# A change to a kernel

A Trainium2 kernel in raw Bass. Each change is traced through the code before it is run; then its result is given, and at the end why.

## The inputs

The reference program's inputs, by name, type and shape:

~~~text
x: float32 [16, 256, 256]
ctx_1024: float32 [16, 77, 256]
L0_attn_w_qkv: float32 [768, 256]
L0_attn_w_out: float32 [256, 256]
L0_attn_b_out: float32 [256]
L0_xattn_Wq: float32 [256, 256]
L0_xattn_bq: float32 [256]
L0_xattn_Wk: float32 [256, 256]
L0_xattn_bk: float32 [256]
L0_xattn_Wv: float32 [256, 256]
L0_xattn_bv: float32 [256]
L0_ffn_ln1_weight: float32 [256]
L0_ffn_ln1_bias: float32 [256]
L0_ffn_ln2_weight: float32 [256]
L0_ffn_ln2_bias: float32 [256]
L0_ffn_qkv_weight: float32 [384, 256]
L0_ffn_proj_weight: float32 [256, 256]
L0_ffn_router_weight: float32 [8, 256]
L0_ffn_moe_w1: float32 [8, 256, 512]
L0_ffn_moe_w2: float32 [8, 512, 256]
~~~

## The kernel

This version passes the check below. Parts that the changes do not touch are left out, as marked.

~~~python
from contextlib import ExitStack
import numpy as np
import concourse.bass as bass
from concourse import mybir
F32 = mybir.dt.float32
F32R = mybir.dt.float32r
BF16 = mybir.dt.bfloat16
I32 = mybir.dt.int32
U32 = mybir.dt.uint32
ALU = mybir.AluOpType
ACT = mybir.ActivationFunctionType
AX = mybir.AxisListType.X
P = 128
B, N, D = 16, 256, 256
TOKENS = B * N
C = D // P
# ... lines 17 to 21 left out
NI = 4
SENDS = 3
GROUPS = TOKENS // P // NI
# ... lines 25 to 33 stand in the diff
BIG = 3.4028234663852886e38
class Steps:
    def __init__(self, eng, sem):
        self.eng, self.sem, self.base, self.n = eng, sem, 0, 0
    def mark(self, ins):
        ins.then_inc(self.sem, 1)
        self.n += 1
        return self.base + self.n
    def need(self, value):
        self.eng.wait_ge(self.sem, value)
    def need_apart(self, value):
        wait_apart(self.eng, self.sem, value)
    def chain(self, ins):
        self.need(self.mark(ins))
# ... lines 48 to 53 left out
        self.base, self.n = entry + count * per, 0
def wait(eng, sem, value):
    if not isinstance(value, int) or value > 0:
        eng.wait_ge(sem, value)
def wait_apart(eng, sem, value):
    eng.wait_ge(sem, value)
    eng.nop(nofuse=True)
def bcast(ap, shape):
    return ap.to_broadcast(shape)
class Batch:
    def __init__(self, turn, par):
        self.turn, self.par, self.n = turn, par, turn * 2 + par
# ... lines 66 to 68 left out
    def there(self):
        return not isinstance(self.n, int) or 0 <= self.n < B
def upto(n):
    return min(n, B) if isinstance(n, int) else n
class Memory:
    def __init__(self, nc, stack, prefix):
        self.nc, self.stack, self.prefix = nc, stack, prefix
    def sb(self, name, shape, dt=F32):
        return self.stack.enter_context(self.nc.sbuf_tensor(f"{self.prefix}_{name}", shape, dt))
    def ps(self, name, shape):
        return self.stack.enter_context(self.nc.psum_tensor(f"{self.prefix}_{name}", shape, F32))
    def sem(self, name):
        return self.stack.enter_context(self.nc.semaphore(f"{self.prefix}_{name}"))
def split_products(nc, out, pairs, start=True, stop=True):
    for i, ((a_hi, a_lo), (b_hi, b_lo)) in enumerate(pairs):
        nc.tensor.matmul(out, a_hi, b_hi, start=(start and i == 0), stop=False)
        nc.tensor.matmul(out, a_hi, b_lo, start=False, stop=False)
        ins = nc.tensor.matmul(out, a_lo, b_hi, start=False, stop=(stop and i == len(pairs) - 1))
    return ins
# ... lines 88 to 93 left out
        ins = nc.vector.bn_aggr(mv[:, t, :], stats[:, t, :])
# ... lines 95 to 97 left out
def context_keys(nc, mem_all, dram, const, kept):
    KEYS = B * CTX
    PIECES = 4
    CH = KEYS // PIECES
    SPLIT_AFTER, X_AFTER = 6, 8
    qk, k_bias = kept["qk"], kept["k_bias"]
    with ExitStack() as stack:
# ... lines 105 to 124 left out
        def out_of(o, ch):
            cols = slice(ch * CH, (ch + 1) * CH)
# ... lines 127 to 149 left out
                nc.gpsimd.tensor_tensor(kept["x_lo"][0][:, :, :], kept["x_t"][0][:, :, :], kept["x_hi"][0][:, :, :].bitcast(F32),
                                        ALU.subtract).then_inc(kept["x_split"], 1)
# ... lines 152 to 230 left out
        resid, x2_out = keep["resid"], keep["x2_out"]
        x_t = kept["x_t"]
        x_hi, x_lo, x_high, x_split = (kept[n] for n in ("x_hi", "x_lo", "x_high", "x_split"))
# ... lines 234 to 346 left out
                def root(which, turns):
                    wait_apart(pool, var_ready[which], turns)
                    nc.gpsimd.tensor_scalar(var[which][:, :], mv[which][:, :, 1], EPS, None, ALU.add).then_inc(var_done[which], 1)
                    pool.wait_ge(var_done[which], turns)
                    nc.gpsimd.tensor_tensor(rstd[which][:, :], var[which][:, :], const["minus_half"][:, 0:T], ALU.pow)\
                      .then_inc(rstd_ready[which], 1)
# ... lines 353 to 645 left out
                        ins = nc.tensor.transpose(p_p[0:CTX, t * P:(t + 1) * P], prob[:, t, :], const["identity"][:, :])
# ... lines 647 to 693 left out
        self.banks = banks
# ... lines 695 to 702 left out
        bank, turn = self.turn(*what)
        wait(pe, self.free[bank], turn)
        return self.banks[bank], self.full[bank]
    def wait_full(self, eng, *what):
        bank, turn = self.turn(*what)
        eng.wait_ge(self.full[bank], turn + 1)
    def read(self, eng, *what):
        self.wait_full(eng, *what)
        bank, _ = self.turn(*what)
        return self.banks[bank], self.free[bank]
    def wait_read(self, eng, *what):
        bank, turn = self.turn(*what)
        eng.wait_ge(self.free[bank], turn + 1)
class Region:
    def __init__(self, nc, start, kbytes):
        self.nc, self.start, self.end = nc, start, start + kbytes * 1024
    def place(self, name, kbyte, shape, dt=F32):
        offset = self.start + int(kbyte * 1024)
        assert offset + 4 * int(np.prod(shape[1:])) <= self.end
        return self.nc.alloc_sbuf_tensor_at(f"region_{name}", shape, dt, offset=offset)
def part(words, at, *dims):
    size = int(np.prod(dims))
    names = [f"d{i}" for i in range(len(dims))]
    return words[:, at:at + size].rearrange(f"p ({' '.join(names)}) -> p {' '.join(names)}", **dict(zip(names, dims)))
class ExpertWeights:
    def __init__(self, nc, m, keep, w1_hi, w2_hi):
        self.nc, self.keep = nc, keep
        self.high = {"w1": w1_hi, "w2": w2_hi}
        self.low = {n: keep[n][:, :, :].bitcast(F32R) for n in ("w1", "w2")}
        self.per = {"w1": C, "w2": K4}
        self.high_made = {n: m.sem(f"{n}_high") for n in ("w1", "w2")}
        self.split = {n: m.sem(f"{n}_split") for n in ("w1", "w2")}
    def make_high(self, name, e):
        rows = slice(e * self.per[name], (e + 1) * self.per[name])
        self.nc.scalar.activation(self.high[name][:, rows, :], self.keep[name][:, rows, :], ACT.Copy).then_inc(self.high_made[name], 1)
    def make_low(self, dve, name, e):
        dve.wait_ge(self.high_made[name], e + 1)
        rows = slice(e * self.per[name], (e + 1) * self.per[name])
        self.nc.vector.tensor_tensor(self.low[name][:, rows, :], self.keep[name][:, rows, :],
                                     self.high[name][:, rows, :].bitcast(F32), ALU.subtract).then_inc(self.split[name], 1)
def second_half(nc, dram, const, keep):
    with ExitStack() as stack:
        m = Memory(nc, stack, "half")
        place = Region(nc, REGION_START, REGION_KB).place
        keep["place"] = place
        keep["banks"] = [m.ps(f"bank{i}", [P, 512]) for i in range(8)]
        weights = ExpertWeights(nc, m, keep, place("w1_hi", 0, [P, E * C, F], F32R), place("w2_hi", 32, [P, E * K4, D], F32R))
# ... lines 750 to 753 left out
        with nc.Block() as block:
# ... lines 755 to 768 left out
                moe["vector"](dve)
            @block.tensor
# ... lines 771 to 779 stand in the diff
def batch_axis_attention(nc, m, dram, const, keep, weights, early):
    BLK = P // B
    HALF = P // 2
    w_qkv, w_proj, w_router, ln1_w, ln1_b, ln2_w, ln2_b = (
        keep[n] for n in ("w_qkv2", "w_proj", "w_router", "ln1_w", "ln1_b", "ln2_w", "ln2_b"))
# ... lines 785 to 788 left out
    place = keep["place"]
# ... lines 790 to 809 left out
    place = m.sb("place", [P, NI, E])
    masked = m.sb("masked", [P, NI, 2, E])
# ... lines 812 to 818 stand in the diff
    def there(g):
# ... lines 820 to 826 stand in the diff
    p_r = keep["banks"][7]
    names = ("pool_const h_var h_rstd xh1_ready k_ready v_turned shift_done exp_done prob_ready "
             "h_ready keep_done xh2_ready logits_mm shifted_ready gates_exp picked_ready place_mm slots_ready "
             "pool_step dve_step").split()
    s = {n: m.sem(n) for n in names}
    keep["keep_done"] = s["keep_done"]
    def gpsimd_program(pool):
        done = s["pool_const"]
        nc.gpsimd.iota(experts[:, :], [[1, E]], base=0, channel_multiplier=0,
                       allow_small_or_imprecise_dtypes=True).then_inc(done, 1)
        nc.gpsimd.iota(segments[:, :], [[SEGMENT, E]], base=0, channel_multiplier=0,
                       allow_small_or_imprecise_dtypes=True).then_inc(done, 1)
# ... lines 839 to 854 stand in the diff
            steps.chain(nc.gpsimd.tensor_scalar(var[:, :], mv_h[:, :, 1], EPS, None, ALU.add))
            wait(pool, s["xh2_ready"], g)
# ... lines 857 to 865 stand in the diff
                rows = resid[:, g * NI + 2 * i:g * NI + 2 * i + 2, 0:D]
# ... lines 867 to 882 stand in the diff
        act.wait_ge(keep["experts_in"], 32 * B)
        for e in early[:2]:
            weights.make_high("w1", e)
        for par in range(2):
            act.wait_ge(x2_out[par], B // 2 * T * 16)
        def first_rows(g):
            if g >= 1:
                for c in range(C):
                    bank_of.wait_full(act, "x", g - 1, c)
            for u in range(NI):
                rows = resid[:, g * NI + u, :]
# ... lines 894 to 997 left out
        steps = Steps(dve, s["dve_step"])
# ... lines 999 to 1106 left out
        for par in range(2):
# ... lines 1108 to 1138 left out
    def tensor_program(pe):
# ... lines 1140 to 1165 left out
        def scores(g):
# ... lines 1167 to 1172 left out
            for b2 in range(BLK // 2):
                for ip in range(2):
                    cols = slice((b2 * 2 + ip) * HALF, (b2 * 2 + ip + 1) * HALF)
                    for x in range(2):
                        for i, (bank, full) in enumerate(fills):
                            half = slice(HALF * i, HALF * (i + 1))
# ... lines 1179 to 1200 left out
        def outputs(g):
# ... lines 1202 to 1205 left out
            for b in range(BLK):
                for i in range(2):
                    for y, (bank, full) in enumerate(fills):
                        half = slice(HALF * y, HALF * (y + 1))
# ... lines 1210 to 1214 left out
        def attended(g):
# ... lines 1216 to 1218 left out
            for y in range(2):
                for r in range(REP):
                    for i, (bank, full) in enumerate(fills):
                        half = slice(HALF * i, HALF * (i + 1))
# ... lines 1223 to 1274 left out
def experts(nc, m, dram, const, keep, weights):
    count, experts, segments, one_e, tile_no = (keep[n] for n in ("count", "experts", "segments", "one_e", "tile_no"))
    n_tiles, up_to, before = m.sb("n_tiles", [P, E]), m.sb("up_to", [P, E]), m.sb("before", [P, E])
    tail_row, tail_i = m.sb("tail_row", [P, E]), m.sb("tail_i", [P, E], I32)
# ... lines 1279 to 1311 stand in the diff
    WIDEST = 4
    TURNS = [(0, 2), (2, 2)] + [(first, WIDEST) for first in range(4, TILES - 4, WIDEST)] + [(TILES - 4, 2), (TILES - 2, 2)]
    SHARED = 4
    FULL = TILES * (E - 1) // E
    y_first = [place(f"y_first{i}", 32 * i, [P, FULL, D]) for i in range(2)]
    y_last = w1[:, 0:4, :].rearrange("p (i a) (b d) -> p i (a b) d", i=2, d=D)
    def y_rows(i, first, wide):
        assert first >= FULL or first + wide <= FULL
        return y_first[i][:, first:first + wide, :] if first < FULL else y_last[:, i, first - FULL:first - FULL + wide, :]
    out_rows = w2[:, :, :]
    en_stats, en_mv = ([part(en_small, first + i * WIDEST * k, WIDEST, k) for i in range(2)]
                       for first, k in ((0, 6), (12 * WIDEST, 2)))
    en_var, en_rstd, en_shift = ([part(en_small, (n + i) * WIDEST, WIDEST) for i in range(2)] for n in (16, 18, 20))
    var_ready, var_done, rstd_ready, shift_ready, out_ready, sum_mm, sum_read = (
        m.sem(n) for n in ("var_ready", "var_done", "rstd_ready", "shift_ready", "out_ready", "sum_mm", "sum_read"))
    SETS = len(keep["banks"]) // 2
    y_in = [m.sem(f"y_in{j}") for j in range(len(TURNS))]
    out_stored = m.sem("out_stored")
    def store(eng, j):
        tiles = slice(TURNS[j][0], sum(TURNS[j]))
        eng.wait_ge(out_ready, j + 1)
        eng.dma_start(dram["out_group"][:, tiles, :], out_rows[:, tiles, :]).then_inc(out_stored, 16)
    def end_sync(sp):
        sp.wait_ge(s["table_ready"], 2)
        landed = [sp.alloc_register(f"landed{par}") for par in range(2)]
        for par in range(2):
# ... lines 1338 to 1340 left out
        for par in range(2):
            sp.wait_ge(ym_out[par], landed[par])
        for j, (first, wide) in enumerate(TURNS):
            for k in range(2):
                sp.dma_start(y_rows(k, first, wide), dram["results_of"][k][:, first:first + wide, :])\
                  .then_inc(y_in[j], 16)
# ... lines 1347 to 1353 stand in the diff
        return TURNS[j][0] + 2 * h, 2
# ... lines 1355 to 1365 stand in the diff
            ins.then_inc(sum_mm, 1)
            if j + 2 < len(TURNS):
                residual(pe, j + 2)
    def end_pool(pool):
        for j, (first, wide) in enumerate(TURNS):
# ... lines 1371 to 1379 left out
    def end_vector(dve, steps):
        V = nc.vector
        def move_mean(j):
            par, wide = j % 2, TURNS[j][1]
# ... lines 1384 to 1388 left out
        for j, (first, wide) in enumerate(TURNS):
            par = j % 2
            rows, more = (y_rows(i, first, wide) for i in range(2))
            dve.wait_ge(y_in[j], 32)
            dve.wait_ge(sum_mm, j + 1)
            for h in range(wide // 2):
                tiles = slice(2 * h, 2 * h + 2)
# ... lines 1396 to 1405 left out
        for j, (first, wide) in enumerate(TURNS):
# ... lines 1407 to 1424 left out
    def plain_repeat(eng):
        def repeat(count):
            with eng.Fori(0, count) as j:
                yield j
        return repeat
# ... lines 1430 to 1448 stand in the diff
            load(j * 2 + 2, 0)
            load(j * 2 + 3, 1)
        load(LAST, 0)
# ... lines 1452 to 1466 stand in the diff
        store_tails(act, E // 2, E)
# ... lines 1468 to 1507 stand in the diff
            steps.chain(V.tensor_tensor(tail_row[:, :], count[:, :], segments[:, :], ALU.add))
            V.tensor_copy(tail_i[:, :], tail_row[:, :]).then_inc(s["tails_ready"], 1)
            wide_shape = [P, MOE_TILES, E]
# ... lines 1511 to 1514 left out
            steps.chain(V.tensor_tensor(hot_t[:, :, :], bcast(expert_f[:, :].unsqueeze(2), wide_shape),
                                        bcast(experts[:, :].unsqueeze(1), wide_shape), ALU.is_equal))
            for table, out in ((before, skip_f), (count, own_f)):
# ... lines 1518 to 1524 stand in the diff
            V.tensor_copy(first_i[:, :], row_at[:, :]).then_inc(s["table_ready"], 1)
        def results_of_real_tiles():
            real = up_to[:, E - 1:E]
            steps.chain(V.tensor_copy(half_i[:, :], real))
# ... lines 1529 to 1535 stand in the diff
        for e in range(1, E // 2):
# ... lines 1537 to 1574 stand in the diff
                split_x(i, i)
            for e in range(E // 2, E):
# ... lines 1577 to 1596 stand in the diff
    def tensor_program(pe):
# ... lines 1598 to 1628 stand in the diff
            pe.reg_load(expert_reg[par], expert_i[0:1, bass.ds(t, 1)])
        def expert_of(par):
            return pe.snap(expert_reg[par], min_val=0, max_val=E - 1)
        def first(turn, t, par):
            turn_x(0, 0, 0)
# ... lines 1634 to 1659 stand in the diff
    return {"sync": sync_program, "gpsimd": gpsimd_program, "scalar": scalar_program, "vector": vector_program, "tensor": tensor_program}
def constants(nc, m, dram):
    const = {
        "identity": m.sb("identity", [P, P]),
        "head_mask": m.sb("head_mask", [P, 8]),
        "minus_half": m.sb("minus_half", [P, NI]),
        "prefix": m.sb("prefix", [P, P], BF16),
        "ones": m.sb("ones", [P, P], BF16),
# ... lines 1668 to 1674 stand in the diff
    identity, head_mask, prefix = const["identity"], const["head_mask"], const["prefix"]
    step, dve_step = m.sem("const_step"), m.sem("const_dve_step")
    def on_gpsimd(pool):
        nc.gpsimd.memset(identity[:, :], 0.0).then_inc(step, 1)
        nc.gpsimd.memset(head_mask[:, :], 1.0).then_inc(step, 1)
        nc.gpsimd.memset(const["minus_half"][:, :], -0.5).then_inc(step, 1)
        nc.gpsimd.memset(prefix[:, :], 1.0).then_inc(step, 1)
        nc.gpsimd.memset(const["ones"][:, :], 1.0).then_inc(step, 1)
        nc.gpsimd.iota(row_i[:, :], [[0, 1]], base=0, channel_multiplier=1).then_inc(step, 1)
# ... lines 1684 to 1686 left out
        nc.gpsimd.affine_select(out=identity[:, :], in_=identity[:, :], compare_op=ALU.not_equal,
                                fill=1.0, base=0, pattern=[[-1, P]], channel_multiplier=1).then_inc(step, 1)
        nc.gpsimd.affine_select(out=head_mask[:, :], in_=head_mask[:, :], compare_op=ALU.is_ge,
                                fill=0.0, base=0, pattern=[[-HD, 8]], channel_multiplier=1).then_inc(step, 1)
        nc.gpsimd.affine_select(out=prefix[:, :], in_=prefix[:, :], compare_op=ALU.is_gt, fill=0.0, base=0,
                                pattern=[[1, P]], channel_multiplier=-1).then_inc(step, 1)
        pool.wait_ge(step, 10)
        nc.gpsimd.affine_select(out=head_mask[:, :], in_=head_mask[:, :], compare_op=ALU.is_ge,
                                fill=0.0, base=HD - 1, pattern=[[HD, 8]], channel_multiplier=-1).then_inc(step, 1)
        pool.wait_ge(step, 11)
    def on_vector(dve):
        steps = Steps(dve, dve_step)
# ... lines 1699 to 1701 left out
        steps.chain(nc.vector.tensor_scalar(limit[:, :], col_f[:, :], row_f[:, 0:1], None, ALU.is_le))
        steps.chain(nc.vector.tensor_scalar(limit[:, :], limit[:, :], -1.0, -LOW, ALU.add, ALU.mult))
# ... lines 1704 to 1711 stand in the diff
    return const
def decoder_kernel(nc, dram):
    with ExitStack() as stack:
        m = Memory(nc, stack, "all")
        def scratch(name, shape):
            return nc.dram_tensor(name, shape, F32, kind="Internal").ap()
        rows = "(t p) d -> p t d"
        dram = dict(dram)
        dram["x_rows"] = dram["x"].rearrange(rows, p=P)
# ... lines 1721 to 1727 stand in the diff
        const = constants(nc, m, dram)
        keep = {"resid": m.sb("resid", [P, TILES, D + 1]), "x2_out": [m.sem(f"x2_out{i}") for i in range(2)],
                "w1": m.sb("w1", [P, E * C, F]), "w2": m.sb("w2", [P, E * K4, D]), "experts_in": m.sem("experts_in"),
                "w_qkv2": m.sb("w_qkv2", [P, C, (REP + 2) * KV * HD]),
                "w_proj": m.sb("w_proj", [P, REP, D]), "w_router": m.sb("w_router", [P, C, E]), "weights_in": m.sem("weights_in")}
        keep |= {name: m.sb(name, [P, C]) for name in ("ln1_w", "ln1_b", "ln2_w", "ln2_b")}
        with ExitStack() as attention_stack:
            n = Memory(nc, attention_stack, "shared")
            kept = {"w_qkv_hi": n.sb("w_qkv_hi", [P, C, 3 * D], F32R), "w_qkv_lo": n.sb("w_qkv_lo", [P, C, 3 * D], F32R),
                    "w_out_hi": n.sb("w_out_hi", [P, C, D], F32R), "w_out_lo": n.sb("w_out_lo", [P, C, D], F32R),
                    "w_v": n.sb("w_v", [P, C, D]),
                    "x_t": [n.sb(f"x_t{i}", [P, C, N]) for i in range(2)], "x_t_in": [n.sem(f"x_t_in{i}") for i in range(2)],
                    "b_out": n.sb("b_out", [P, D]), "b_v": n.sb("b_v", [P, D]), "qk": n.sb("qk", [P, C, B * CTX]),
                    "k_bias": n.sb("k_bias", [P, B * CTX]), "weights_in": n.sem("weights_in"),
                    "x_hi": [n.sb(f"x_hi{i}", [P, C, N], F32R) for i in range(2)],
                    "x_lo": [n.sb(f"x_lo{i}", [P, C, N], F32R) for i in range(2)],
                    "x_high": n.sem("x_high"), "x_split": n.sem("x_split")}
            context_keys(nc, m, dram, const, kept)
            two_attentions(nc, m, dram, const, kept, keep)
        keep |= {
            "xh2": [m.sb(f"xh2{i}", [P, NI, ROW]) for i in range(SENDS)],
            "slot_u": [m.sb(f"slot_u{i}", [P, NI, 2], U32) for i in range(SENDS)],
            "count": m.sb("count", [P, E]),
            "experts": m.sb("experts", [P, E]),
# ... lines 1752 to 1758 stand in the diff
def kernel(x, ctx_1024, L0_attn_w_qkv, L0_attn_w_out, L0_attn_b_out, L0_xattn_Wq, L0_xattn_bq, L0_xattn_Wk, L0_xattn_bk,
           L0_xattn_Wv, L0_xattn_bv, L0_ffn_ln1_weight, L0_ffn_ln1_bias, L0_ffn_ln2_weight, L0_ffn_ln2_bias,
# ... lines 1761 to 1797 left out
    dram = {
        name: nc.dram_tensor(f"in_{name}_dram", a.shape, mybir.dt.from_np(a.dtype), kind="ExternalInput").ap()
        for name, a in arrays.items()
    }
    dram["out"] = nc.dram_tensor("out_0_dram", (TOKENS, D), F32, kind="ExternalOutput").ap()
# ... lines 1803 to 1805 left out
~~~

## The check

Each version is built for the chip and then run in the instruction-level simulator with its race detector on. The run must end, and the outputs must be finite and agree with the reference within bounds. A version can fail by a data race, a semaphore race, a deadlock, NaN or inf, wrong values, a read of memory that it has not written, or a refusal by the build. The simulator fills memory that was never written with NaN and refuses most reads of bytes that still belong to an earlier tile.

## Change 1, to the kernel above

~~~diff
--- before.py
+++ after.py
@@ -25,9 +25,11 @@
 TILES = TOKENS // P
 E, F = 8, 512
 K4 = F // P
-SEGMENT = TOKENS + P
+PAIR = 2
+WIDE = PAIR * P
+SEGMENT = TOKENS + WIDE
 ROW = D + 5
-MOE_TILES = 2 * TOKENS // P + E - 1
+MOE_TILES = 2 * TOKENS // WIDE + E - 1
 REGION_START, REGION_KB = 143328, 84
 EPS = 1e-5
 LOW = -1e38
@@ -771,9 +773,9 @@
             def _(pe):
                 attention["tensor"](pe)
                 moe["tensor"](pe)
-def send_rows(nc, dram, keep, g, tiles):
-    for u in tiles:
-        for k in range(2):
+def send_rows(nc, dram, keep, g, numbers):
+    for number in numbers:
+        for u, k in (divmod(number, 2),):
             nc.gpsimd.indirect_dma_start(
                 out=dram["dispatched"], out_offset=bass.IndirectOffsetOnAxis(ap=keep["slot_u"][g % SENDS][:, u, k:k + 1], axis=0),
                 in_=keep["xh2"][g % SENDS][:, u, :], in_offset=None).then_inc(keep["scattered"][g % SENDS], 16)
@@ -812,7 +814,7 @@
     hot = m.sb("hot", [P, NI, 2, E])
     slot = m.sb("slot", [P, NI, 2])
     tokens = m.sb("tokens", [P, TILES])
-    tail_no = m.sb("tail_no", [P, 1])
+    tail_no = m.sb("tail_no", [P, PAIR])
     xh2, slot_u, count, experts, segments, one_e, tile_no, tail = (
         keep[n] for n in ("xh2", "slot_u", "count", "experts", "segments", "one_e", "tile_no", "tail"))
     resid, x2_out = keep["resid"], keep["x2_out"]
@@ -820,7 +822,7 @@
         return 0 <= g < GROUPS
     order = []
     for n in range(-2, GROUPS + 1):
-        for what, g, parts in (("s", n, 2), ("kv", n + 1, 1), ("q", n + 1, 2), ("p", n, 2), ("x", n + 2, 2), ("o", n, 2),
+        for what, g, parts in (("s", n, 2), ("q", n + 1, 2), ("kv", n + 1, 1), ("x", n + 2, 2), ("p", n, 2), ("o", n, 2),
                                ("v", n + 1, 2), ("a", n, 2), ("h", n - 1, 2)):
             order += [(what, g, i) for i in range(parts) if there(g)]
     bank_of = Banks(m, "bank", keep["banks"][:7], order)
@@ -839,16 +841,16 @@
         nc.gpsimd.memset(picked[:, NI, :], 0.0).then_inc(done, 1)
         nc.gpsimd.memset(count[:, :], 0.0).then_inc(done, 1)
         nc.gpsimd.memset(one_e[:, :], 1.0).then_inc(done, 1)
-        nc.gpsimd.memset(tail[:, :], 0.0).then_inc(done, 1)
-        nc.gpsimd.iota(tail_no[:, :], [[0, 1]], base=2 * TOKENS, channel_multiplier=1,
+        nc.gpsimd.memset(tail[:, :, :], 0.0).then_inc(done, 1)
+        nc.gpsimd.iota(tail_no[:, :], [[1, PAIR]], base=2 * TOKENS, channel_multiplier=PAIR,
                        allow_small_or_imprecise_dtypes=True).then_inc(done, 1)
         nc.gpsimd.iota(tile_no[:, :], [[1, MOE_TILES]], base=0, channel_multiplier=0,
                        allow_small_or_imprecise_dtypes=True).then_inc(done, 1)
         nc.gpsimd.iota(tokens[:, :], [[1, TILES]], base=0, channel_multiplier=N // P,
                        allow_small_or_imprecise_dtypes=True).then_inc(done, 1)
         pool.wait_ge(done, 9)
-        nc.gpsimd.memset(tail[:, D + 1:D + 3], -1.0).then_inc(done, 1)
-        nc.gpsimd.tensor_copy(tail[:, D:D + 1], tail_no[:, :]).then_inc(done, 1)
+        nc.gpsimd.memset(tail[:, :, D + 1:D + 3], -1.0).then_inc(done, 1)
+        nc.gpsimd.tensor_copy(tail[:, :, D:D + 1], tail_no[:, :].unsqueeze(2)).then_inc(done, 1)
         steps = Steps(pool, s["pool_step"])
         def root(g):
             wait_apart(pool, s["h_var"], g + 1)
@@ -857,9 +859,9 @@
             steps.chain(nc.gpsimd.tensor_tensor(rstd_h[:, :], var[:, :], const["minus_half"][:, :], ALU.pow))
             steps.chain(nc.gpsimd.tensor_tensor(mean[:, :], mv_h[:, :, 0], rstd_h[:, :], ALU.mult))
             nc.gpsimd.tensor_scalar(shift_h[:, :], mean[:, :], -1.0, None, ALU.mult).then_inc(s["h_rstd"], 1)
-        def scatter(g, tiles):
+        def scatter(g, numbers):
             wait_apart(pool, s["slots_ready"], g + 1)
-            send_rows(nc, dram, keep, g, tiles)
+            send_rows(nc, dram, keep, g, numbers)
         def residual(g):
             pool.wait_ge(s["h_ready"], 2 * g + 2)
             for i in range(2):
@@ -867,16 +869,19 @@
                 nc.gpsimd.tensor_tensor(rows, rows, h_rows[:, 2 * i:2 * i + 2, :], ALU.add).then_inc(s["keep_done"], 1)
         for n in range(1, GROUPS):
             if there(n - 3):
-                scatter(n - 3, range(0, 3))
-            root(n - 1)
+                bank_of.wait_full(pool, "s", n, 1)
+                scatter(n - 3, range(0, 5))
             residual(n - 1)
             if there(n - 3):
-                scatter(n - 3, range(3, NI))
-        scatter(GROUPS - 3, range(0, 3))
+                scatter(n - 3, range(5, 6))
+            root(n - 1)
+            if there(n - 3):
+                scatter(n - 3, range(6, 2 * NI))
+        scatter(GROUPS - 3, range(0, 6))
         root(GROUPS - 1)
-        scatter(GROUPS - 3, range(3, NI))
-        scatter(GROUPS - 2, range(NI))
-        scatter(GROUPS - 1, range(NI))
+        scatter(GROUPS - 3, range(6, 2 * NI))
+        scatter(GROUPS - 2, range(2 * NI))
+        scatter(GROUPS - 1, range(2 * NI))
         residual(GROUPS - 1)
     def scalar_program(act):
         act.wait_ge(keep["weights_in"], 128)
@@ -1279,33 +1284,40 @@
     count_i, tiles_i = m.sb("count_i", [P, E], I32), m.sb("tiles_i", [P, E], I32)
     half_i, half_f, landed_i = m.sb("half_i", [P, 1], I32), m.sb("half_f", [P, 2]), m.sb("landed_i", [P, 2], I32)
     place, xh2 = keep["place"], [rows[:, :, :].rearrange("p u d -> p (u d)") for rows in keep["xh2"]]
-    wide, tables = place("wide", 68, [P, MOE_TILES, E]), place("tables", 70.25, [P, 6, MOE_TILES])
-    hot_t, en_small = place("hot_t", 72, [P, MOE_TILES, E]), place("en_small", 74.25, [P, 22 * 4])
+    spare = keep["w_qkv2"][:, :, :].rearrange("p c d -> p (c d)")
+    tables, en_small = part(spare, 0, 6, MOE_TILES), part(spare, 6 * MOE_TILES, 22 * 4)
+    wide, hot_t = place("wide", 72, [P, MOE_TILES, E]), place("hot_t", 74, [P, MOE_TILES, E])
+    out_place = part(xh2[2], 0, P)
     skip_f, own_f, row_at, expert_f = (tables[:, i, :] for i in range(4))
     expert_i, first_i = (tables[:, i, :].bitcast(I32) for i in (4, 5))
     w1, w2 = keep["w1"], keep["w2"]
     w1_hi, w2_hi, w1_lo, w2_lo = weights.high["w1"], weights.high["w2"], weights.low["w1"], weights.low["w2"]
-    xm = [part(xh2[0], i * ROW, ROW) for i in range(2)]
-    xm_t = [part(xh2[0], 2 * ROW + i * C * P, C, P) for i in range(2)]
-    x_hi, x_lo = ([place(f"x_{name}{i}", at + i, [P, C, P], F32R) for i in range(2)] for name, at in (("hi", 64), ("lo", 66)))
-    hid_hi, hid_lo = ([place(f"hid_{name}{i}", at + 2 * i, [P, K4, P], F32R) for i in range(2)] for name, at in (("hi", 76), ("lo", 80)))
-    hid = [keep["w_proj"][:, 2 * i:2 * i + 2, :].rearrange("p r d -> p (r d)") for i in range(2)]
-    ym = [keep["w_qkv2"][:, i, 0:D] for i in range(2)]
-    token = [m.sb(f"token{i}", [P, ROW - D]) for i in range(2)]
-    hit = m.sb("hit", [P, 2])
-    hit_gate = m.sb("hit_gate", [P, 2])
-    gate = [m.sb(f"gate{i}", [P, 1]) for i in range(2)]
-    home_f = [m.sb(f"home_f{i}", [P, 1]) for i in range(2)]
-    home = [m.sb(f"home{i}", [P, 1], U32) for i in range(2)]
+    xm = [part(xh2[0], i * PAIR * ROW, PAIR, ROW) for i in range(2)]
+    xm_t = [place(f"xm_t{i}", 80 + 2 * i, [P, C, WIDE]) for i in range(2)]
+    x_hi = [place(f"x_hi{i}", 28 + 2 * i, [P, C, WIDE], F32R) for i in range(2)]
+    x_lo = [place(f"x_lo{i}", 80 + 2 * i, [P, C, WIDE], F32R) for i in range(2)]
+    w1_own = [place(f"w1_own{i}", 8 * i, [P, 2 * C, F], F32R) for i in range(2)]
+    hid = [place(f"hid{i}", 64 + 4 * i, [P, K4, WIDE]) for i in range(2)]
+    hid_hi = [place(f"hid_hi{i}", 72 + 4 * i, [P, K4, WIDE], F32R) for i in range(2)]
+    hid_lo = [place(f"hid_lo{i}", 64 + 4 * i, [P, K4, WIDE], F32R) for i in range(2)]
+    ym = [keep["w_proj"][:, PAIR * i:PAIR * (i + 1), :] for i in range(2)]
+    token = [m.sb(f"token{i}", [P, PAIR, ROW - D]) for i in range(2)]
+    hit = m.sb("hit", [P, PAIR, 2])
+    hit_gate = m.sb("hit_gate", [P, PAIR, 2])
+    gate = [m.sb(f"gate{i}", [P, PAIR]) for i in range(2)]
+    home_f = [m.sb(f"home_f{i}", [P, PAIR]) for i in range(2)]
+    home = [m.sb(f"home{i}", [P, PAIR], U32) for i in range(2)]
     banks = keep["banks"]
-    p_x = banks[0][:, 0:C * P].rearrange("p (c n) -> p c n", n=P)
-    p_h, p_y = banks[1:3], banks[5:7]
-    p_t = [bank[:, 0:K4 // 2 * P].rearrange("p (c n) -> p c n", n=P) for bank in banks[3:5]]
+    p_x = banks[0][:, :].rearrange("p (c n) -> p c n", n=WIDE)
+    p_h = [[bank[:, :].rearrange("p (c n) -> p c n", n=WIDE) for bank in banks[1 + 2 * i:3 + 2 * i]] for i in range(2)]
+    p_y = [bank[:, :].rearrange("p (k d) -> p k d", d=D) for bank in banks[5:7]]
     names = ("table_ready token_ready tails_ready tails_out x_mm x_ready x_high x_split h_mm "
-             "hid_ready t_mm hid_high hid_split y_mm y_ready home_ready dve_step").split()
+             "hid_ready hid_high hid_split y_mm y_ready home_ready dve_step").split()
     s = {n: m.sem(n) for n in names}
     xm_in = [m.sem(f"xm_in{i}") for i in range(2)]
     ym_out = [m.sem(f"ym_out{i}") for i in range(2)]
+    w1_in = [m.sem(f"w1_in{i}") for i in range(2)]
+    w1_stored = m.sem("w1_stored")
     LAST = MOE_TILES - 1
     HALVES = (slice(0, K4 // 2), slice(K4 // 2, K4))
     assert MOE_TILES % 2 == 1
@@ -1347,7 +1359,7 @@
         for j in range(SHARED + 1, len(TURNS), 2):
             store(sp, j)
         for par in range(2):
-            sp.wait_ge(ym_out[par], 16 * (LAST // 2 + 1 - par))
+            sp.wait_ge(ym_out[par], 16 * PAIR * (LAST // 2 + 1 - par))
     def sums(j, h):
         return keep["banks"][(7, 5, 0, 6, 2, 1, 3, 4)[2 * (j % SETS) + h]][:, :]
     def pair_of(j, h):
@@ -1355,11 +1367,11 @@
     def residual(pe, j):
         wait(pe, sum_read, j - SETS + 1)
         for h in range(TURNS[j][1] // 2):
-            nc.tensor.matmul(sums(j, h), const["out_place"][:, :], keep["resid"][:, slice(pair_of(j, h)[0], sum(pair_of(j, h))), 0:D], start=True, stop=False)
+            nc.tensor.matmul(sums(j, h), out_place[:, :], keep["resid"][:, slice(pair_of(j, h)[0], sum(pair_of(j, h))), 0:D], start=True, stop=False)
     def end_tensor(pe):
         for j in range(len(TURNS)):
             if j == 2:
-                pe.wait_ge(s["y_ready"], MOE_TILES)
+                pe.wait_ge(s["y_ready"], MOE_TILES * PAIR)
             pe.wait_ge(y_in[j], 32)
             for h in range(TURNS[j][1] // 2):
                 ins = nc.tensor.matmul(sums(j, h), const["identity"][:, :], y_rows(0, *pair_of(j, h)), start=False, stop=True)
@@ -1430,19 +1442,26 @@
     def store_tails(eng, first, past):
         eng.wait_ge(s["tails_ready"], 1)
         with eng.Fori(first, past) as e:
-            row = eng.value_load(tail_i[0:1, bass.ds(e, 1)], min_val=0, max_val=E * SEGMENT - P)
-            eng.dma_start(dram["dispatched"][bass.ds(row, P), :], keep["tail"][:, :]).then_inc(s["tails_out"], 16)
+            row = eng.value_load(tail_i[0:1, bass.ds(e, 1)], min_val=0, max_val=E * SEGMENT - WIDE)
+            eng.dma_start(dram["dispatched"][bass.ds(row, WIDE), :].rearrange("(p k) d -> p k d", k=PAIR), keep["tail"][:, :, :]).then_inc(s["tails_out"], 16)
+    def store_w1(sp, e):
+        sp.wait_ge(weights.split["w1"], e + 1)
+        for i, part_of in enumerate((w1_hi, w1_lo)):
+            sp.dma_start(dram["w1_parts"][e, :, i * C:(i + 1) * C, :].bitcast(F32), part_of[:, e * C:(e + 1) * C, :].bitcast(F32)).then_inc(w1_stored, 16)
     def sync_program(sp):
+        for e in range(E):
+            store_w1(sp, e)
         store_tails(sp, 0, E // 2)
         sp.wait_ge(s["tails_out"], 16 * E)
         for i in range(SENDS):
             sp.wait_ge(keep["scattered"][i], (GROUPS + SENDS - 1 - i) // SENDS * NI * 2 * 16)
         sp.wait_ge(s["table_ready"], 1)
+        sp.wait_ge(w1_stored, 2 * E * 16)
         def load(t, par):
-            row = sp.value_load(first_i[0:1, bass.ds(t, 1)], min_val=0, max_val=E * SEGMENT - P)
+            row = sp.value_load(first_i[0:1, bass.ds(t, 1)], min_val=0, max_val=E * SEGMENT - WIDE)
             wait(sp, s["x_mm"], t - 1)
             wait(sp, s["token_ready"], t - 1)
-            sp.dma_start(xm[par][:, :], dram["dispatched"][bass.ds(row, P), :]).then_inc(xm_in[par], 16)
+            sp.dma_start(xm[par], dram["dispatched"][bass.ds(row, WIDE), :].rearrange("(p k) d -> p k d", k=PAIR)).then_inc(xm_in[par], 16)
         load(0, 0)
         load(1, 1)
         with sp.Fori(0, (MOE_TILES - 3) // 2) as j:
@@ -1452,15 +1471,32 @@
         end_sync(sp)
     def gpsimd_program(pool):
         def send(turn, par):
-            wait_apart(pool, s["y_ready"], turn * 2 + par + 1)
-            nc.gpsimd.indirect_dma_start(
-                out=dram["results"], out_offset=bass.IndirectOffsetOnAxis(ap=home[par][:, 0:1], axis=0),
-                in_=ym[par], in_offset=None).then_inc(ym_out[par], 16)
+            for k in range(PAIR):
+                wait_apart(pool, s["y_ready"], turn * 2 * PAIR + (par * PAIR + k + 1))
+                nc.gpsimd.indirect_dma_start(
+                    out=dram["results"], out_offset=bass.IndirectOffsetOnAxis(ap=home[par][:, k:k + 1], axis=0),
+                    in_=ym[par][:, k, :], in_offset=None).then_inc(ym_out[par], 16)
+        def load_w1(t, par):
+            expert = pool.value_load(expert_i[0:1, bass.ds(t, 1)], min_val=0, max_val=E - 1)
+            wait(pool, s["h_mm"], 2 * (t - 1))
+            nc.gpsimd.dma_start(w1_own[par][:, :, :], dram["w1_parts"][bass.ds(expert, 1), :, :, :].rearrange("e p c f -> p (e c) f"))\
+              .then_inc(w1_in[par], 16)
+        pool.wait_ge(s["table_ready"], 1)
+        pool.wait_ge(w1_stored, 2 * E * 16)
+        load_w1(0, 0)
+        load_w1(1, 1)
+        load_w1(2, 0)
         send(0, 0)
+        load_w1(3, 1)
         send(0, 1)
-        with pool.Fori(0, LAST // 2 - 1) as j:
+        with pool.Fori(0, LAST // 2 - 2) as j:
+            load_w1(j * 2 + 4, 0)
             send(j + 1, 0)
+            load_w1(j * 2 + 5, 1)
             send(j + 1, 1)
+        load_w1(LAST, 0)
+        send(LAST // 2 - 1, 0)
+        send(LAST // 2 - 1, 1)
         send(LAST // 2, 0)
         end_pool(pool)
     def scalar_program(act):
@@ -1468,40 +1504,37 @@
         act.wait_ge(keep["keep_done"], GROUPS * 2)
         def x_copy(t, par):
             act.wait_ge(s["x_mm"], t + 1)
-            wait(act, s["x_split"], t - 1)
+            wait(act, s["h_mm"], 2 * (t - 1))
             for c in range(C):
                 ins = nc.scalar.activation(xm_t[par][:, c, :], p_x[:, c, :], ACT.Identity,
                                            bias=keep["ln2_b"][:, c:c + 1], scale=keep["ln2_w"][:, c:c + 1])
             ins.then_inc(s["x_ready"], 1)
-        def gelu(t, par):
-            act.wait_ge(s["h_mm"], t + 1)
-            wait(act, s["t_mm"], 2 * (t - 1))
-            nc.scalar.activation(hid[par], p_h[par][:, :], ACT.Gelu_apprx_tanh).then_inc(s["hid_ready"], 1)
-        def hid_high(t, par):
+        def hidden(t, par):
             wait(act, s["y_mm"], t - 1)
             for half, cs in enumerate(HALVES):
-                act.wait_ge(s["t_mm"], 2 * t + half + 1)
-                nc.scalar.activation(hid_hi[par][:, cs, :], p_t[half], ACT.Copy).then_inc(s["hid_high"], 1)
+                act.wait_ge(s["h_mm"], 2 * t + (half + 1))
+                nc.scalar.activation(hid[par][:, cs, :], p_h[par][half], ACT.Gelu_apprx_tanh).then_inc(s["hid_ready"], 1)
+                act.wait_ge(s["hid_ready"], 2 * t + (half + 1))
+                nc.scalar.activation(hid_hi[par][:, cs, :], hid[par][:, cs, :], ACT.Copy).then_inc(s["hid_high"], 1)
         def first(turn, t, par):
             x_copy(0, 0)
             x_copy(1, 1)
+            hidden(0, 0)
             step(turn, t, par)
         def step(turn, t, par, more=True):
-            gelu(t, par)
-            hid_high(t, par)
             if more:
                 x_copy(t + 2, par)
+            hidden(t + 1, 1 - par)
         def end(turn, t, par):
-            gelu(t, par)
-            hid_high(t, par)
+            pass
         moe_pipeline(first, step, end, plain_repeat(act))
         end_scalar(act)
     def vector_program(dve):
         V = nc.vector
         steps = Steps(dve, s["dve_step"])
         def tile_table():
-            steps.chain(V.tensor_scalar(count_i[:, :], count[:, :], float(P - 1), None, ALU.add))
-            steps.chain(V.tensor_scalar(tiles_i[:, :], count_i[:, :], 7, None, ALU.logical_shift_right))
+            steps.chain(V.tensor_scalar(count_i[:, :], count[:, :], float(WIDE - 1), None, ALU.add))
+            steps.chain(V.tensor_scalar(tiles_i[:, :], count_i[:, :], 8, None, ALU.logical_shift_right))
             steps.chain(V.tensor_copy(n_tiles[:, :], tiles_i[:, :]))
             steps.chain(V.tensor_tensor_scan(up_to[:, :], one_e[:, :], n_tiles[:, :], 0.0, ALU.mult, ALU.add))
             steps.chain(V.tensor_tensor(before[:, :], up_to[:, :], n_tiles[:, :], ALU.subtract))
@@ -1518,7 +1551,7 @@
                 steps.chain(V.tensor_tensor(wide[:, :, :], hot_t[:, :, :], bcast(table[:, :].unsqueeze(1), wide_shape), ALU.mult))
                 steps.chain(V.tensor_reduce(out[:, :], wide[:, :, :], AX, ALU.add))
             steps.chain(V.tensor_tensor(skip_f[:, :], tile_no[:, :], skip_f[:, :], ALU.subtract))
-            steps.chain(V.scalar_tensor_tensor(skip_f[:, :], skip_f[:, :], float(P), own_f[:, :], ALU.mult, ALU.min))
+            steps.chain(V.scalar_tensor_tensor(skip_f[:, :], skip_f[:, :], float(WIDE), own_f[:, :], ALU.mult, ALU.min))
             steps.chain(V.scalar_tensor_tensor(row_at[:, :], expert_f[:, :], float(SEGMENT), skip_f[:, :],
                                                ALU.mult, ALU.add))
             steps.mark(V.tensor_copy(expert_i[:, :], expert_f[:, :]))
@@ -1529,7 +1562,7 @@
             steps.chain(V.tensor_scalar(half_i[:, :], half_i[:, :], 1, None, ALU.logical_shift_right))
             steps.chain(V.tensor_copy(half_f[:, 1:2], half_i[:, :]))
             steps.chain(V.tensor_tensor(half_f[:, 0:1], real, half_f[:, 1:2], ALU.subtract))
-            steps.chain(V.tensor_scalar(half_f[:, :], half_f[:, :], 16.0, None, ALU.mult))
+            steps.chain(V.tensor_scalar(half_f[:, :], half_f[:, :], 16.0 * PAIR, None, ALU.mult))
             V.tensor_copy(landed_i[:, :], half_f[:, :]).then_inc(s["table_ready"], 1)
         tile_table()
         results_of_real_tiles()
@@ -1537,38 +1570,37 @@
             weights.make_low(dve, "w2", e)
         def gates_and_homes(t, par):
             dve.wait_ge(s["token_ready"], t + 1)
-            steps.chain(V.tensor_tensor(hit[:, :], token[par][:, 1:3],
-                                        bcast(expert_f[:, bass.ds(t, 1)], [P, 2]), ALU.is_equal))
-            steps.mark(V.tensor_tensor(hit_gate[:, :], hit[:, :], token[par][:, 3:5], ALU.mult))
-            other, rows = (hit[:, 1:2], TOKENS) if par == 0 else (hit[:, 0:1], -TOKENS)
-            steps.chain(V.scalar_tensor_tensor(home_f[par][:, :], other, float(rows), token[par][:, 0:1],
+            steps.chain(V.tensor_tensor(hit[:, :, :], token[par][:, :, 1:3],
+                                        bcast(expert_f[:, bass.ds(t, 1)].unsqueeze(2), [P, PAIR, 2]), ALU.is_equal))
+            steps.mark(V.tensor_tensor(hit_gate[:, :, :], hit[:, :, :], token[par][:, :, 3:5], ALU.mult))
+            other, rows = (hit[:, :, 1], TOKENS) if par == 0 else (hit[:, :, 0], -TOKENS)
+            steps.chain(V.scalar_tensor_tensor(home_f[par][:, :], other, float(rows), token[par][:, :, 0],
                                                ALU.mult, ALU.add))
-            V.tensor_tensor(gate[par][:, :], hit_gate[:, 0:1], hit_gate[:, 1:2], ALU.add)\
+            V.tensor_tensor(gate[par][:, :], hit_gate[:, :, 0], hit_gate[:, :, 1], ALU.add)\
              .then_inc(s["home_ready"], 1)
         def copy_token(turn, par):
             dve.wait_ge(xm_in[par], turn * 16 + 16)
             wait(dve, s["home_ready"], turn * 2 + par - 1)
-            V.tensor_copy(token[par][:, :], xm[par][:, D:ROW]).then_inc(s["token_ready"], 1)
+            V.tensor_copy(token[par][:, :, :], xm[par][:, :, D:ROW]).then_inc(s["token_ready"], 1)
         def split_x(t, par):
             dve.wait_ge(s["x_ready"], t + 1)
-            wait(dve, s["h_mm"], t - 1)
+            wait(dve, s["h_mm"], 2 * (t - 1))
             V.tensor_copy(x_hi[par][:, :, :], xm_t[par][:, :, :]).then_inc(s["x_high"], 1)
             dve.wait_ge(s["x_high"], t + 1)
-            V.tensor_tensor(x_lo[par][:, :, :], xm_t[par][:, :, :], x_hi[par][:, :, :].bitcast(F32), ALU.subtract)\
-             .then_inc(s["x_split"], 1)
+            V.tensor_tensor(x_lo[par][:, :, :], xm_t[par][:, :, :], x_hi[par][:, :, :].bitcast(F32), ALU.subtract).then_inc(s["x_split"], 1)
         def split_hidden(t, par):
-            wait(dve, s["y_mm"], t - 1)
             for half, cs in enumerate(HALVES):
-                dve.wait_ge(s["hid_high"], 2 * t + half + 1)
-                V.tensor_tensor(hid_lo[par][:, cs, :], p_t[half], hid_hi[par][:, cs, :].bitcast(F32),
+                dve.wait_ge(s["hid_high"], 2 * t + (half + 1))
+                V.tensor_tensor(hid_lo[par][:, cs, :], hid[par][:, cs, :], hid_hi[par][:, cs, :].bitcast(F32),
                                 ALU.subtract).then_inc(s["hid_split"], 1)
         def y_gated(turn, t, par):
-            wait(dve, ym_out[par], turn * 16)
+            wait(dve, ym_out[par], turn * 16 * PAIR)
             dve.wait_ge(s["home_ready"], t + 1)
             steps.mark(V.tensor_scalar(home[par][:, :], home_f[par][:, :], float(par * TOKENS), None, ALU.add))
             dve.wait_ge(s["y_mm"], t + 1)
-            V.tensor_scalar(ym[par], p_y[par][:, 0:D], gate[par][:, 0:1], None, ALU.mult)\
-             .then_inc(s["y_ready"], 1)
+            for k in range(PAIR):
+                V.tensor_scalar(ym[par][:, k, :], p_y[par][:, k, :], gate[par][:, k:k + 1], None, ALU.mult)\
+                 .then_inc(s["y_ready"], 1)
         def first(turn, t, par):
             for i in range(2):
                 copy_token(0, i)
@@ -1577,20 +1609,21 @@
                 weights.make_low(dve, "w2", e)
             gates_and_homes(0, 0)
             gates_and_homes(1, 1)
+            steps.mark(V.tensor_copy(out_place[:, :].rearrange("p (t b) -> p t b", t=B),
+                                     const["identity"][:, :].rearrange("p (b t) -> p t b", t=B)))
+            split_hidden(0, 0)
             copy_token(1, 0)
-            split_hidden(t, par)
-            split_x(t + 2, par)
+            split_x(2, 0)
+            split_hidden(1, 1)
         def step(turn, t, par, more=True):
             y_gated(turn if par else turn - 1, t - 1, 1 - par)
             gates_and_homes(t + 1, 1 - par)
             if more:
                 copy_token(turn + 1, par)
-            split_hidden(t, par)
-            if more:
                 split_x(t + 2, par)
+            split_hidden(t + 1, 1 - par)
         def end(turn, t, par):
             y_gated(turn if par else turn - 1, t - 1, 1 - par)
-            split_hidden(t, par)
             y_gated(turn, t, par)
         moe_pipeline(first, step, end, lambda count: steps.repeat(count, 2 * 4))
         end_vector(dve, steps)
@@ -1598,31 +1631,29 @@
         def turn_x(turn, t, par):
             pe.wait_ge(xm_in[par], turn * 16 + 16)
             wait(pe, s["x_ready"], t)
-            for c in range(C):
-                ins = nc.tensor.transpose(p_x[:, c, :], xm[par][:, c * P:(c + 1) * P], const["identity"][:, :])
+            for k in range(PAIR):
+                for c in range(C):
+                    ins = nc.tensor.transpose(p_x[:, c, k * P:(k + 1) * P], xm[par][:, k, c * P:(c + 1) * P], const["identity"][:, :])
             ins.then_inc(s["x_mm"], 1)
-        def pairs(hi, lo, w_hi, w_lo, per, expert):
-            own_hi, own_lo = (w[:, bass.ds(expert * per, per), :] for w in (w_hi, w_lo))
-            return [((hi[:, c, :], lo[:, c, :]), (own_hi[:, c, :], own_lo[:, c, :])) for c in range(per)]
-        def up(t, par, expert):
+        def up(turn, t, par):
+            pe.wait_ge(w1_in[par], turn * 16 + 16)
             pe.wait_ge(s["x_split"], t + 1)
-            wait(pe, s["hid_ready"], t - 1)
-            split_products(nc, p_h[par][:, :], pairs(x_hi[par], x_lo[par], w1_hi, w1_lo, C, expert))\
-                .then_inc(s["h_mm"], 1)
-        def turn_hidden(t, par):
-            pe.wait_ge(s["hid_ready"], t + 1)
-            wait(pe, s["hid_split"], 2 * t)
+            wait(pe, s["hid_ready"], 2 * (t - 1))
+            own_hi, own_lo = (w1_own[par][:, i * C:(i + 1) * C, :] for i in range(2))
             for half in range(2):
-                for c in range(K4 // 2):
-                    cols = slice((half * K4 // 2 + c) * P, (half * K4 // 2 + c + 1) * P)
-                    ins = nc.tensor.transpose(p_t[half][:, c, :], hid[par][:, cols], const["identity"][:, :])
-                ins.then_inc(s["t_mm"], 1)
+                for j in range(K4 // 2):
+                    cols = slice((half * K4 // 2 + j) * P, (half * K4 // 2 + j + 1) * P)
+                    ins = split_products(nc, p_h[par][half][:, j, :], [
+                        ((own_hi[:, c, cols], own_lo[:, c, cols]), (x_hi[par][:, c, :], x_lo[par][:, c, :])) for c in range(C)])
+                ins.then_inc(s["h_mm"], 1)
         def down(t, par, expert):
-            wait(pe, s["y_ready"], t - 1)
-            parts = pairs(hid_hi[par], hid_lo[par], w2_hi, w2_lo, K4, expert)
-            for half, cs in enumerate(HALVES):
-                pe.wait_ge(s["hid_split"], 2 * t + half + 1)
-                ins = split_products(nc, p_y[par][:, 0:D], parts[cs], start=(half == 0), stop=(half == 1))
+            wait(pe, s["y_ready"], PAIR * (t - 1))
+            pe.wait_ge(s["hid_split"], 2 * t + 2)
+            own_hi, own_lo = (w[:, bass.ds(expert * K4, K4), :] for w in (w2_hi, w2_lo))
+            for k in range(PAIR):
+                rows = slice(k * P, (k + 1) * P)
+                ins = split_products(nc, p_y[par][:, k, :], [
+                    ((hid_hi[par][:, f, rows], hid_lo[par][:, f, rows]), (own_hi[:, f, :], own_lo[:, f, :])) for f in range(K4)])
             ins.then_inc(s["y_mm"], 1)
         expert_reg = [pe.alloc_register(f"expert{i}") for i in range(2)]
         def read_expert(t, par):
@@ -1634,26 +1665,22 @@
             turn_x(0, 1, 1)
             read_expert(0, 0)
             read_expert(1, 1)
-            pe.wait_ge(weights.split["w1"], E)
-            up(0, 0, expert_of(0))
-            turn_hidden(0, 0)
+            up(0, 0, 0)
             turn_x(1, 2, 0)
-            up(1, 1, expert_of(1))
+            up(0, 1, 1)
             pe.wait_ge(weights.split["w2"], E)
+            down(0, 0, expert_of(0))
         def step(turn, t, par, more=True):
-            down(t - 1, 1 - par, expert_of(1 - par))
             read_expert(t + 1, 1 - par)
-            turn_hidden(t, par)
             if more:
                 turn_x(turn + 1, t + 2, par)
-            up(t + 1, 1 - par, expert_of(1 - par))
+            up(turn + par, t + 1, 1 - par)
+            down(t, par, expert_of(par))
         def end(turn, t, par):
-            down(t - 1, 1 - par, expert_of(1 - par))
-            turn_hidden(t, par)
+            down(t, par, expert_of(par))
             pe.wait_ge(keep["keep_done"], GROUPS * 2)
             residual(pe, 0)
             residual(pe, 1)
-            down(t, par, expert_of(par))
         pe.wait_ge(s["table_ready"], 1)
         moe_pipeline(first, step, end, plain_repeat(pe))
         end_tensor(pe)
@@ -1668,7 +1695,6 @@
         "ident_b": m.sb("ident_b", [P, P], BF16),
         "hidden_keys": m.sb("hidden_keys", [P, 512], BF16),
         "own_kv": m.sb("own_kv", [P, KV]),
-        "out_place": m.sb("out_place", [P, P]),
         "lane_rows": m.sb("lane_rows", [P, 1]),
     }
     row_i, row_f, col_f, limit = m.sb("row_i", [P, 1], I32), m.sb("row_f", [P, 1]), m.sb("col_f", [P, B]), m.sb("limit", [P, B])
@@ -1704,8 +1730,6 @@
         steps.mark(nc.vector.tensor_copy(const["hidden_keys"][:, :].rearrange("p (n t) -> p n t", t=B),
                                          bcast(limit[:, :].unsqueeze(1), [P, 32, B])))
         steps.mark(nc.vector.tensor_copy(const["ident_b"][:, :], identity[:, :]))
-        steps.mark(nc.vector.tensor_copy(const["out_place"][:, :].rearrange("p (t b) -> p t b", t=B),
-                                         identity[:, :].rearrange("p (b t) -> p t b", t=B)))
         steps.mark(nc.vector.tensor_scalar(const["lane_rows"][:, :], row_f[:, :], float(N - N // P), None, ALU.mult))
         steps.chain(nc.vector.tensor_tensor(const["own_kv"][:, :], head_mask[:, 0:KV], head_mask[:, KV:2 * KV], ALU.add))
     const |= {"on_gpsimd": on_gpsimd, "on_vector": on_vector}
@@ -1721,7 +1745,8 @@
         dram["moe_w1_rows"] = dram["moe_w1"].rearrange("p e c f -> p (e c) f")
         dram["moe_w2_rows"] = dram["moe_w2"].rearrange("p e k h -> p (e k) h")
         dram["dispatched"] = scratch("dispatched", [E * SEGMENT, ROW])
-        dram["results"] = scratch("results", [3 * TOKENS + P, D])
+        dram["w1_parts"] = nc.dram_tensor("w1_parts", [E, P, 2 * C, F], F32R, kind="Internal").ap()
+        dram["results"] = scratch("results", [3 * TOKENS + WIDE, D])
         dram["results_of"] = [dram["results"][k * TOKENS:(k + 1) * TOKENS, :].rearrange("(p i) d -> p i d", p=P)
                               for k in range(2)]
         dram["out_group"] = dram["out"].rearrange("(p i) d -> p i d", p=P)
@@ -1752,7 +1777,7 @@
             "segments": m.sb("segments", [P, E]),
             "one_e": m.sb("one_e", [P, E]),
             "tile_no": m.sb("tile_no", [P, MOE_TILES]),
-            "tail": m.sb("tail", [P, ROW]),
+            "tail": m.sb("tail", [P, PAIR, ROW]),
             "scattered": [m.sem(f"scattered{i}") for i in range(SENDS)],
         }
         second_half(nc, dram, const, keep)
~~~

### Trace

1. Hunks in order.
- Constants: PAIR=2, WIDE=256, SEGMENT=4352, MOE_TILES=8192/256+7=39.
- `send_rows`: tiles become numbers split by `divmod`.
- `tail_no`, `tail`: PAIR rows per partition.
- `order`: q before kv, x before p.
- Pool loop: scatter pieces, a new wait on `s`, residual before root.
- Expert buffers: `tables`, `en_small` in `w_qkv2`; `out_place` in `xh2[2]`; `xm_t`, `x_lo`, `x_hi`, `w1_own`, `hid*` in the region; `ym` in `w_proj`; new PSUM views; `w1_in`, `w1_stored`.
- sync: `store_w1`, wider loads and tails. Pool: `load_w1`, two sends per tile.
- ACT, DVE, PE: new pipeline, `t_mm` removed.
- Constants and DRAM: `out_place` gone, `w1_parts` new, `results` enlarged.

2. Scatter numbers: ranges 0–4, 5, 6–7 cover eight; the tail form is 0–5, 6–7. Each group still gives 8·16=128, matching `NI * 2 * 16`.

3. Does the pool's `wait_full(pool, "s", n, 1)` wait on itself? In list order s(n) follows h(n-2), which needs root(n-2), done one pool trip earlier; root(n-1) comes after. `residual(n-1)` needs only `h_ready`. No printed cycle appears. The attention bodies are left out.

4. The new bank order has 17 entries per trip over seven banks. Seven back: p0 takes s0's bank, o0 takes q0's, v0 takes kv's, v1 takes x0's, a0 takes x1's, next s0 takes o1's. Each predecessor is issued earlier by list order. The consumers' queue positions are left out, so this stays a small residue.

5. Region KB. `w1_own` 0–16, `x_hi` 28–32, `hid`/`hid_lo` 64–72, `hid_hi` 72–80, `xm_t`/`x_lo` 80–84. The end 82+2=84 meets the assert exactly. `wide` is 39·8·4=1248 bytes at 72, `hot_t` at 74. In `w_qkv2`, 6·39+88=322 words. Its size is C(REP+2)·KV·HD, and old `ym` took 256 words from each of its two C rows, so at least 512 exist. `xm` uses 2·522=1044=4·261 words of `xh2[0]`. Attention's users of 74–75.2 KB are left out.

6. Can `w1_own` or `x_hi` overwrite `w1_hi` before it is stored? `store_w1` waits `split["w1"]`, so the DVE has read the high part. The pool waits `w1_stored` 2·8·16=256 before `load_w1`. `x_hi` is written by `split_x`, behind `x_ready`, `x_mm`, `xm_in`, and SP's load follows its own wait for 256. Both close. Do all w1 splits precede this? The MoE DVE program shown makes only w2 lows, and the old PE waited for `split["w1"]` E, so they come from attention, which runs first.

7. DMA legality: the stores bitcast both sides to F32, a plain copy. `load_w1` has an F32R destination and is issued from GpSimd; the Trainium skill's DMA page says a float32r destination always casts and that casts belong to SWDGE. The source is `[1,128,4,512]` regrouped to `[128,4,512]`, matching `w1_own`. The merged e dimension has size one.

8. `w1_in`: load 0 gives 16. Load 2 waits `h_mm` 2, after up(0) waited 16; no two loads share a semaphore in flight. Pool trips: loads 0,1,2, send 0, load 3, send 1; then 17 trips load 4..37 and send 2..35; load 38; sends 36,37,38. All 39 are covered. `up(turn + par, t + 1, 1 - par)` gives t=1→turn 1 for tile 2, t=2→turn 1 for tile 3, both needing 32.

9. Deadlock by hand. PE: up0, x2, up1, down0. ACT hidden(0) meets `h_mm` 2, then x_copy(2), then hidden(1) at 4. DVE: split_hidden(0), token 2, split_x(2), split_hidden(1). down0 meets `hid_split` 2. PE step 1: x3 needs `x_ready` 3, given; up(2) needs load 2, issued before send(0,0); down(1) needs 4. DVE step 1 gates tile 0, the pool sends it, then load 3 needs `h_mm` 4. PE step 2 up(3) follows. Middle t=20: up(21), down(20) needs `y_ready` 38, tile 18 gated at DVE step 19. Last: step 37 makes up(38), end makes down(38). No circular wait.

10. In-place buffers: `x_lo` is `xm_t`. x_copy(t) and split_x(t) wait `h_mm` 2(t-1), so up(t-2) has read it. `hid_lo` is `hid`: hidden(t) waits `y_mm` t-1, so down(t-2) is complete; the ACT read for `hid_hi` precedes `hid_high`, which the DVE awaits. The write uses the same addresses as its input.

11. PSUM: `p_h` uses banks 1–4, one per half; up(t) waits `hid_ready` 2(t-1), so both halves of t-2 were read. `p_y` is one bank of two 256-column groups, opened one after the other. Does the second `start=True` destroy the first? The Trainium skill's PSUM page says the first matmul flag clears bits, not data, and the first group is already closed. `y_mm` comes after both. End residuals: bank 7, bank 0, then 2,1 and 3,4; down(38) follows `hid_split` 78, so their readers are finished. Bank 5 waits for `y_ready` 78.

12. Values. xm row p,k is dispatched row 2p+k; the transpose puts it at column kP+p; down uses `rows` k and writes partition p, gated by `gate[:, k]` and sent by `home[:, k]`. These agree. Highest tail home is 3·4096+255, below 3·4096+256. Highest load row is 7·4352+4096, exactly the limit 8·4352−256.

13. `ym_out`: two sends add 32; y_gated waits turn·32, so tail rows of one parity are not in flight twice. `landed` is scaled by 16·PAIR; the final values are 640 and 608. `steps.repeat(count, 2 * 4)`: each step still has one mark in y_gated and three in gates.

14. `out_place`: `xh2[2]` last serves group 5; the DVE writes it after `copy_token`, behind SP's scattered waits. Later chains wait past its mark before `split_hidden`, which the PE awaits. Closed.

15. End loads: `y_first[0]` covers 0–28 KB, over `w1_own`, and `y_first[1]` covers w2. Lines 1338–1340 are left out; any wait there on `y_mm` keeps its meaning because that count remains one per tile. `y_last` over w1 follows `w1_stored`.

16. Space outside the region: tail adds 1044 bytes, `out_place` frees 512 and `tile_no` 128, with small growth elsewhere. The total cannot be formed.

17. No fault was found. The riskiest access is `load_w1` over live `w1_hi`, closed by `pool.wait_ge(w1_stored, 2 * E * 16)`. The residue is the bank order and unseen region users. A pass is forecast.

Verdict before the run: it passes the check (chance of passing: 75 in 100).

### Result

The version failed with a data race.

~~~text
RaceCondition: Single-core race (core 0)
WRITE(region_y_first0_2510) without proper synchronization with prior op READ(region_w1_own0_2502) which is PE instruction #4192, but this WRITE is only synchronized with PE instructions through #4190. The current op is SDMA packets on HWDGE queue of SP (qSPDynamicHW) engines 0,1,2,3,4,5,6,7,8,9,10,11,12,13,14,15 (#189 on engine 0).
Prior Instruction I-7509 :  PE Matmult out=[dt.float32@half_bank1_set:[[512, 128], [1, 256]]] in=[dt.float32r@region_x_lo0_2500_set:[[512, 128], [1, 256]], dt.float32r@region_w1_own0_2502_set:[[2048, 128], [1, 128]]] start_tensor_calc=False stop_tensor_calc=False tile_size=(128, 128) tile_position=(0, 0) 
Current Instruction I-2679 :  SP DMACopy wait:S[ex_ym_out1]>=R[SP_landed1] out=[dt.float32@region_y_first0_2510_set:[[7168, 128], [1, 512]]] in=[dt.float32@results_set:[[8192, 128], [1, 512]]] queue=qSPDynamicHW mode=Copy oob_is_err=True cce_op=AluOpType.bypass single_packet=False ant_dge_precooked=True  update:S[ex_y_in0]+=16
~~~

## Trying a fix

The message says that SP's first load into `y_first0` overwrites `w1_own0` while PE #4192, a product of `up`, reads it; the load is ordered behind PE only through #4190. The load waits for `landed`, counted by `results_of_real_tiles` from the real tiles, while `up` also runs for padding tiles up to tile 38. `y_first[0]` covers `FULL` = 28 KB, the weights of experts 0 to 6. Padding tiles likely use expert 7, so their old reads lay above it. The line that places `w1_own` at KB 0 to 16 moves every tile's reads below it. A repair can order SP's loads behind the last `up`: `h_mm` at 2·39 = 78. One wait in `end_sync` covers both `w1_own` buffers; the region above has no printed free 16 KB.

~~~diff
--- before.py
+++ after.py
@@ -1353,4 +1353,5 @@
         for par in range(2):
             sp.wait_ge(ym_out[par], landed[par])
+        sp.wait_ge(s["h_mm"], 2 * MOE_TILES)
         for j, (first, wide) in enumerate(TURNS):
             for k in range(2):
~~~

Each of the 39 tiles adds two to `h_mm`, so 78 follows every read of both `w1_own` buffers, and each `up` already waited for its `w1_in`. No circular wait arises: SP has issued `load(LAST, 0)` before `end_sync`, and PE needs SP again only at `y_in`. `x_hi` starts at KB 28, where `y_first[0]` ends, and `w2_hi` keeps its old cover. The remaining risk is a second fault in the end phase or in left-out lines that this race hid. Chance of passing: 85 in 100.

The patched version passed the check.

The run confirms that the added wait for 78 closes the reported race and hides no second fault in the simulator; the patched version was not run on a chip. It cures the fault but orders more than needed: loads into `y_first[1]` and `y_last`, which touch no `w1_own`, wait too, so their overlap with spare tiles' `up` is lost. Rows 4 to 15 of `w1`, which no printed line uses after `w1_stored`, could perhaps hold `w1_own`; this was not run. That spare tiles use expert 7 rests on left-out lines.

## Why change 1 failed

The rule comes from the code and the message: an early load, released by a count of real tiles, may land only in bytes that spare tiles no longer use. Before the change the stop at seven eighths, `FULL = TILES * (E - 1) // E`, likely kept that rule. On a chip the racing matmul spoils only spare tiles, whose tail gates are zero, but a spare tile's `load_w1` can overwrite loaded results: likely harm, not run.

The trace in hindsight. Step 15 went wrong. It saw the overlap, "`y_first[0]` covers 0–28 KB, over `w1_own`", then closed it on "any wait there on `y_mm` keeps its meaning", a wait assumed rather than found. Step 13 noted that `landed` was scaled but did not compare it with the full totals that it computed, 640 and 608; the gap is the spare tiles. The pool's `load_w1(LAST, 0)` and PE's `up` run for those tiles whatever the count.

Asking why `FULL` stops at seven eighths would have shown what the old layout spared and the new one did not. Step 17 then named the wrong end of the buffer's life: `load_w1` over live `w1_hi` is ordered by `w1_stored`, while the end load over live `w1_own` had no such wait until the patched version added one.

To carry over. When a buffer moves into memory that a later phase reuses, check the later phase's wait against every remaining user, including padding tiles that a data-dependent count such as `landed` leaves out.
